# A change to a kernel

A Trainium2 kernel in raw Bass. Each change is traced through the code before it is run; then its result is given, and at the end why.

## The inputs

From the reference program:

~~~python
kernel_name = 'mk_adaln_d1_jaxref_r8_b235f4'
_drawn_inputs = setup_inputs
def setup_inputs(seed: int=0):
    np.random.seed(seed)
    _w = jnp.asarray
    def _L0_attn_setup():
        import jax, jax.numpy as jnp
        import numpy as np
        DIM = 128
        HEADS = 16
        DIM_HEAD = 64
        key = jax.random.key(seed)
        ks = jax.random.split(key, 6)
        inner = HEADS * DIM_HEAD
        s = lambda fan_in: 1.0 / np.sqrt(fan_in)
        return {'x': jax.random.normal(ks[0], (4, 512, DIM), dtype=jnp.float32), 'W_qkv': jax.random.normal(ks[1], (DIM, inner * 3), dtype=jnp.float32) * s(DIM), 'W_f': jax.random.normal(ks[2], (DIM_HEAD, DIM_HEAD), dtype=jnp.float32) * s(DIM_HEAD), 'b_f': jax.random.normal(ks[3], (DIM_HEAD,), dtype=jnp.float32) * 0.01, 'W_out': jax.random.normal(ks[4], (inner, DIM), dtype=jnp.float32) * s(inner), 'b_out': jax.random.normal(ks[5], (DIM,), dtype=jnp.float32) * 0.01}
    _L0_attn_in = _L0_attn_setup()
    def _L0_ffn_setup():
        import jax, jax.numpy as jnp
        import numpy as np
        D_MODEL = 128
        D_FFN = 256
        N_EXPERTS = 8
        TOP_K = 2
        B, S = (2, 256)
        LN_EPS = 1e-05
        key = jax.random.key(seed)
        ks = jax.random.split(key, 6)
        scale = 0.02
        x = jax.random.normal(ks[0], (B, S, D_MODEL), dtype=jnp.float32)
        w_router = jax.random.normal(ks[1], (N_EXPERTS, D_MODEL), dtype=jnp.float32) * scale
        w_gate = jax.random.normal(ks[2], (N_EXPERTS, D_FFN, D_MODEL), dtype=jnp.float32) * scale
        w_up = jax.random.normal(ks[3], (N_EXPERTS, D_FFN, D_MODEL), dtype=jnp.float32) * scale
        w_down = jax.random.normal(ks[4], (N_EXPERTS, D_MODEL, D_FFN), dtype=jnp.float32) * scale
        ln_gamma = jnp.ones((D_MODEL,), dtype=jnp.float32)
        ln_beta = jnp.zeros((D_MODEL,), dtype=jnp.float32)
        return {'x': x, 'w_router': w_router, 'w_gate': w_gate, 'w_up': w_up, 'w_down': w_down, 'ln_gamma': ln_gamma, 'ln_beta': ln_beta}
    _L0_ffn_in = _L0_ffn_setup()
    _L0_c = _w((lambda *s: np.random.randn(*s).astype(np.float32) * 0.05)(4, 128))
    _L0_wmod = _w((lambda *s: np.random.randn(*s).astype(np.float32) * 0.05)(128, 6 * 128) * 128 ** (-0.5))
    _d = {'L0_attn_x': _L0_attn_in['x'], 'L0_attn_W_qkv': _L0_attn_in['W_qkv'], 'L0_attn_W_f': _L0_attn_in['W_f'], 'L0_attn_b_f': _L0_attn_in['b_f'], 'L0_attn_W_out': _L0_attn_in['W_out'], 'L0_attn_b_out': _L0_attn_in['b_out'], 'L0_ffn_w_router': _L0_ffn_in['w_router'], 'L0_ffn_w_gate': _L0_ffn_in['w_gate'], 'L0_ffn_w_up': _L0_ffn_in['w_up'], 'L0_ffn_w_down': _L0_ffn_in['w_down'], 'L0_ffn_ln_gamma': _L0_ffn_in['ln_gamma'], 'L0_ffn_ln_beta': _L0_ffn_in['ln_beta'], 'L0_c': _L0_c, 'L0_wmod': _L0_wmod}
    _x0 = _d['L0_attn_x']
    _d['L0_attn_x'] = jax.random.normal(jax.random.fold_in(jax.random.key(seed), 1), (4, 1024, 128), dtype=_x0.dtype)
    del _x0
    return _d
def setup_inputs(seed=0):
    import zlib
    import numpy as np
    out = dict(_drawn_inputs(seed))
    spreads = {'L0_ffn_ln_gamma': (1.0, 0.2), 'L0_ffn_ln_beta': (0.0, 0.324)}
    factors = {'L0_attn_W_f': 3.586, 'L0_attn_b_f': 8.0, 'L0_attn_b_out': 4.715}
    for name, (base, spread) in spreads.items():
        noise = np.random.default_rng([zlib.crc32(name.encode()), seed]).standard_normal(out[name].shape)
        drawn = base * np.exp(spread * noise) if base else spread * noise
        out[name] = jnp.asarray(drawn.astype(out[name].dtype))
    for name, factor in factors.items():
        out[name] = (out[name] * factor).astype(out[name].dtype)
    return out
~~~

## The kernel

This version passes the check below. Parts that the changes do not touch are left out, as marked.

~~~python
from contextlib import ExitStack
import concourse.bass as bass
from concourse import mybir
ALU = mybir.AluOpType
ACT = mybir.ActivationFunctionType
F32 = mybir.dt.float32
F32R = mybir.dt.float32r
BF16 = mybir.dt.bfloat16
U32 = mybir.dt.uint32
AX_X = mybir.AxisListType.X
P = 128
def build_block(nc, x, wqkv, wf, bf, wout, bout, wrouter, wgate, wup, wdown, gamma, beta, cond, wmod, out):
    B, N, C = x.shape
    D = wf.shape[0]
    INNER = wout.shape[0]
    H = INNER // D
    E, F, _ = wgate.shape
    T = N // P
    G = T // 4
    NJ = INNER // P
    S = (2 * N + E * (P - 1)) // P
    NQ = (S + 3) // 4
    W = -(-S // 8)
    EPS = 1e-5
    BIG = 3.0e38
    assert C == P and D == 64 and H == 2 * NJ and F == 2 * P and T == 8 and E == 8 and G == 2
    ctx = ExitStack()
    with ctx:
        def sb(name, shape, dt=F32):
            return ctx.enter_context(nc.sbuf_tensor(name, shape, dt))
        def sem(name):
            return ctx.enter_context(nc.semaphore(name))
# ... lines 33 to 40 left out
        before = sb("before", [P, E, E])
        iota_s = sb("iota_s", [P, S, E])
        neg_half = sb("neg_half", [P, T])
        nothing = sb("nothing", [P, 1])
# ... lines 45 to 113 left out
        over = sb("over", [P, E, T])
        n_tiles = sb("n_tiles", [P, E])
        prior = sb("prior", [P, E, E])
# ... lines 117 to 143 left out
        bank = [ctx.enter_context(nc.psum_tensor(f"bank{i}", [P, 512], F32)) for i in range(8)]
        rows_in = nc.dram_tensor("rows_in", [S * P, P], F32, kind="Internal").ap()
        rows_out = nc.dram_tensor("rows_out", [S * P, P], F32, kind="Internal").ap()
# ... lines 147 to 163 left out
        sm = {n: sem(n) for n in names}
        hs_in = [sem(f"hs_in{q}") for q in range(NQ)]
        gathered = [sem(f"gathered{g}") for g in range(G)]
        Z = (0, 1, 4)
        MB = (6, 7, 2, 3)
        FT, HT, YB = 2, 3, 4
        SETUP_JOBS = 2 + 6 + 2 * B + 4 + 4 + E + 4
        def quad(q):
            return range(4 * q, min(4 * q + 4, S))
        block = ctx.enter_context(nc.Block())
        @block.sync
        def _(sp):
# ... lines 176 to 193 left out
            def load_x(b):
                at = bass.ds(b * (N * C), N * C)
                sp.dma_start(x_sb[:, :, :], x_flat[at].rearrange("(t p c) -> p t c", p=P, c=C)
                             ).then_inc(sm["x_in"], 16)
            def load_rows(b, dst):
                sp.wait_ge(sm["scattered"], b * (32 * T) + 32 * T)
                for q in range(NQ):
                    n = len(quad(q))
                    sp.dma_start(dst[:, 4 * q:4 * q + n, :],
                                 rows_in[4 * q * P:(4 * q + n) * P, :].rearrange("(s p) c -> p s c", p=P)
                                 ).then_inc(hs_in[q], 16)
            def store_rows(b):
                for q in range(NQ):
                    n = len(quad(q))
                    sp.wait_ge(sm["y_copied"], b * S + 4 * q + n)
                    sp.dma_start(rows_out[4 * q * P:(4 * q + n) * P, :].rearrange("(s p) c -> p s c", p=P),
                                 y_sb[:, 4 * q:4 * q + n, :]).then_inc(sm["y_stored"], 16)
            def store(b):
                at = bass.ds(b * (N * C), N * C)
                sp.wait_ge(sm["res_ready"], b + 1)
                sp.dma_start(out_flat[at].rearrange("(t p c) -> p t c", p=P, c=C), res[:, :, :]
                             ).then_inc(sm["stored"], 16)
            def load_again(b):
                sp.wait_ge(sm["x_used"], b + 2)
                load_x(b)
            def step(b, prev):
                sp.wait_ge(sm["x2_ready"], prev * G + G)
                load_x(b + 1)
                load_rows(prev, hs)
                load_again(b)
                store_rows(prev)
                store(prev)
# ... lines 226 to 242 left out
        def _(pool):
            n = [0]
            def link(ins):
                n[0] += 1
                ins.then_inc(pool_chain, 1)
                pool.wait_ge(pool_chain, n[0])
# ... lines 249 to 259 left out
            pool.memset(before[:, :, :], 1.0)
            link(pool.memset(iota_e[:, :, :], 0.0))
            def select(ap, compare, fill, base, pattern, per_row):
                link(pool.affine_select(out=ap, in_=ap, compare_op=compare, fill=fill, base=base,
                                        pattern=pattern, channel_multiplier=per_row))
            select(lower_bf[:, :], ALU.is_gt, 0.0, 0, [[1, P]], -1)
            sel_v = sel_f[:, :, :].rearrange("p j (s e) -> p j s e", s=2)
            for base in (0, -32):
                select(sel_v, ALU.not_equal, 1.0, base, [[-2, NJ], [-1, 2], [0, D]], 1)
            for s in range(2):
                select(head_mask[s * D:(s + 1) * D, :, :], ALU.not_equal, 1.0, -s, [[-2, NJ], [1, H]], 0)
            select(before[:, :, :], ALU.is_gt, 0.0, 0, [[1, E], [-1, E]], 0)
            pool.iota(iota_e[:, :, :], [[0, T], [1, E]], base=0, channel_multiplier=0,
                      allow_small_or_imprecise_dtypes=True)
            pool.iota(step128[:, :, :], [[0, E], [P, T]], base=0, channel_multiplier=0,
                      allow_small_or_imprecise_dtypes=True)
            link(pool.iota(iota_s[:, :, :], [[1, S], [0, E]], base=0, channel_multiplier=0,
                           allow_small_or_imprecise_dtypes=True))
            pool.memset(ones_col[:, :], 1.0).then_inc(const_ready, 1)
            def rsqrt(k, b):
                _, _, var_e, rstd, _ = norm_of[k]
                pool.wait_ge(sm[f"var{k}"], b + 1)
                pool.tensor_tensor(rstd[:, :], var_e[:, :], neg_half[:, :], ALU.pow).then_inc(sm[f"rstd{k}"], 1)
            def hold(name, value):
                pool.wait_ge(sm[name], value)
                pool.tensor_tensor(nothing[:, :], nothing[:, :], nothing[:, :], ALU.add).then_inc(held, 1)
            def sum_keys(b, routed=None, combined=None):
                if routed is not None:
                    rsqrt(2, routed)
                for t in range(1, T):
                    if t == 3 and combined is not None:
                        rsqrt(3, combined)
                    if t == 7 and combined is not None:
                        pool.wait_ge(sm["y_modulated"], combined + 1)
                        pool.tensor_tensor(res[:, :, :], y[:, :, :], res[:, :, :], ALU.add
                                           ).then_inc(sm["res_ready"], 1)
                    pool.wait_ge(sm["k_relu"], b * 2 * T + 2 * t + 2)
                    if t >= 2:
                        pool.wait_ge(sm["k_added"], b * (T - 1) + t - 1)
                    pool.tensor_tensor(k_sum[:, :], kf[:, 0, :] if t == 1 else k_sum[:, :], kf[:, t % 2, :],
                                       ALU.add).then_inc(sm["k_added"], 1)
            def scatter(b, end=0):
                if not (isinstance(b, int) and b == 0):
                    pool.wait_ge(held, 2 * B - 3 if end else b * 2)
                hold("route_ready", b + 1)
                for t in range(T):
                    for k in range(2):
                        at = slots_i[:, end, k * T + t:k * T + t + 1]
                        pool.indirect_dma_start(out=rows_in, out_offset=bass.IndirectOffsetOnAxis(at, 0),
                                                in_=h2[:, t, :], in_offset=None).then_inc(sm["scattered"], 16)
            def gather(b, end=0):
                pool.wait_ge(held, 2 * B - 1 if end else (2 * B - 2 if isinstance(b, int) else b * 2 + 1))
                hold("y_stored", b * (16 * NQ) + 16 * NQ)
                for t in range(T):
                    for k, y_k in enumerate((y1, y2)):
                        at = slots_i[:, end, k * T + t:k * T + t + 1]
                        pool.indirect_dma_start(out=y_k[:, t, :], out_offset=None, in_=rows_out,
                                                in_offset=bass.IndirectOffsetOnAxis(at, 0)
                                                ).then_inc(gathered[t // 4], 16)
            rsqrt(1, 0)
            pool.wait_ge(sm["stored"], 16)
            sum_keys(0)
            rsqrt(1, 1)
            sum_keys(1, 0)
            scatter(0)
            with pool.Fori(1, B - 1) as b:
                rsqrt(1, b + 1)
                gather(b - 1)
                sum_keys(b + 1, b, b - 1)
                scatter(b)
            rsqrt(2, B - 1)
            scatter(B - 1, 1)
            gather(B - 2)
            rsqrt(3, B - 2)
            pool.wait_ge(sm["y_taken"], (B - 1) * G)
            gather(B - 1, 1)
            rsqrt(3, B - 1)
        @block.scalar
        def _(act):
            act.dma_start(c_nat[:, :], cond).then_inc(in_cond, 16)
            act.dma_start(wmod_sb[:, :], wmod).then_inc(in_cond, 16)
            act.dma_start(wr_nat[:, :], wrouter).then_inc(in_cond, 16)
            act.dma_start(wg_nat, wgate.rearrange("e (k p) c -> p (e k) c", p=P)).then_inc(in_gu, 16)
            act.dma_start(wu_nat, wup.rearrange("e (k p) c -> p (e k) c", p=P)).then_inc(in_gu, 16)
            job = [0]
            def evac(dst):
                act.wait_ge(su_full, job[0] + 1)
                src = bank[job[0] % 8][:, 0:512]
                act.activation(dst, src, ACT.Copy).then_inc(su_act, 1)
                job[0] += 1
            act.wait_ge(su_full, 1)
            act.activation(wr_t[:, :], bank[0][:, 0:E], ACT.Copy)
            act.activation(c_t[:, :], bank[0][:, 16:16 + B], ACT.Silu).then_inc(su_act, 1)
            act.wait_ge(su_act, 1)
            for b in range(B):
                act.activation(c_b[:, b, :], c_t[:, b:b + 1].to_broadcast([P, P]), ACT.Copy).then_inc(c_wide, 1)
            job[0] = 1
            act.wait_ge(su_full, 2)
            act.activation(ga_col[:, :, 0], bank[1][:, 0:B], ACT.Copy).then_inc(su_act, 1)
            job[0] = 2
            for k in range(6):
                evac(wt[:, 4 * k:4 * k + 4, :])
            for k in range(2 * B):
                half = mod[:, (k // 2) * 768 + (k % 2) * 384:(k // 2) * 768 + (k % 2) * 384 + 384]
                act.wait_ge(su_full, job[0] + 1)
                act.activation(half, bank[job[0] % 8][:, 0:384], ACT.Copy).then_inc(su_act, 1)
                job[0] += 1
            for k in range(4):
                evac(wqk_hi[:, k // 2, (k % 2) * 512:(k % 2) * 512 + 512])
            for k in range(4):
                evac(vo[:, 4 * k:4 * k + 4, :])
            for e in range(E):
                evac(wgu_hi[:, e * 512:e * 512 + 512])
            for k in range(4):
                evac(wd[:, k * 512:k * 512 + 512])
            def transposed(b):
                for g in range(G):
                    act.wait_ge(sm["ht_full"], b * G + g + 1)
                    act.activation(ht_hi[:, g * 512:g * 512 + 512], bank[g][:, :], ACT.Copy).then_inc(sm["ht_act"], 1)
            def normalise(k, b, dst, src):
                _, _, _, rstd, shift_k = norm_of[k]
                act.wait_ge(sm[f"shift{k}"], b + 1)
                for t in range(T):
                    ins = act.activation(dst[:, t, :], src[:, t, :], ACT.Identity, scale=rstd[:, t:t + 1],
                                         bias=shift_k[:, t:t + 1])
                ins.then_inc(sm[f"normed{k}"], 1)
            def keys(b, routed=None, combined=None):
                for i in range(2 * T):
                    act.wait_ge(sm["k_biased"], b * 2 * T + i + 1)
                    half = kf[:, (i // 2) % 2, (i % 2) * 512:(i % 2) * 512 + 512]
                    act.activation(half, half, ACT.Relu).then_inc(sm["k_relu"], 1)
                    if routed is not None and i == 2 * 1 + 1:
                        normalise(2, routed, h2, x2)
                    if routed is not None and i == 2 * 4 + 1:
                        tokens_copied(routed)
                    if combined is not None and i == 2 * 4 + 1:
                        normalise(3, combined, y, y)
                    if routed is not None and i == 2 * 6 + 1:
                        gap_tanh(routed)
            def tokens_copied(b):
                for g in range(G):
                    act.wait_ge(sm["h2t_full"], b * G + g + 1)
                    act.activation(h2t[:, g * 512:g * 512 + 512], bank[6 + g][:, :], ACT.Copy
                                   ).then_inc(sm["h2t_copied"], 1)
            def gap_tanh(b):
                act.wait_ge(sm["gap_ready"], b + 1)
                act.activation(th[:, :], gap[:, :], ACT.Tanh, scale=0.5).then_inc(sm["tanh_done"], 1)
            def q_relu(b, g):
                for j in range(NJ):
                    i = NJ * g + j
                    act.wait_ge(sm["q_full"], b * G * NJ + i + 1)
                    act.activation(q_act[:, g, j, :], bank[Z[i % 3]][:, :], ACT.Relu, bias=bf_col[:, 0:1]
                                   ).then_inc(sm["q_ready"], 1)
            def norms(b, g):
                act.wait_ge(sm["norm_full"], b * G + g + 1)
                if g:
                    act.wait_ge(sm["normt_full"], b * G + g)
                act.activation(norm_sb[:, :], bank[5 - g][0:H, :], ACT.Copy).then_inc(sm["norm_copied"], 1)
            def recips(b, g):
                act.wait_ge(sm["rt_full"], b * G + g + 1)
                act.activation(r_parts[0:64, g, :], bank[6 + g][0:64, :], ACT.Copy).then_inc(sm["r_hi"], 1)
            def queries(b, combined=None):
                act.wait_ge(sm["g_done"], b * T + T)
                if combined is not None:
                    act.wait_ge(sm["res_ready"], combined + 1)
                for k in range(2):
                    act.activation(gt_sb[:, k * 512:k * 512 + 512], bank[2 + k][:, :], ACT.Copy
                                   ).then_inc(sm["gt_copied"], 1)
                q_relu(b, 0)
                for k in range(4):
                    act.wait_ge(sm["m_full"], b * 4 + k + 1)
                    mb = bank[MB[k]][:, :].rearrange("p (a s d) -> p a s d", a=2, s=2)
                    act.activation(m_sb[0:D, 2 * k:2 * k + 2, :], mb[0:D, :, 0, :], ACT.Copy)
                    act.activation(m_sb[D:P, 2 * k:2 * k + 2, :], mb[D:P, :, 1, :], ACT.Copy
                                   ).then_inc(sm["m_copied"], 1)
                q_relu(b, 1)
                norms(b, 0)
            def experts(b, during=None, routed=None, combined=None):
                def fhi(q):
                    w = len(quad(q)) * P
                    act.wait_ge(sm["ft_full"], b * NQ + q + 1)
                    if q >= 2:
                        act.wait_ge(sm["gu_full"], b * S + 4 * q - 4)
                    act.activation(hst_hi[:, q % 2, 0:w], bank[FT][:, 0:w], ACT.Copy).then_inc(sm["ft_hi"], 1)
                fhi(0)
                if during is not None:
                    norms(during, 1)
                    transposed(during + 1)
                for i in range(S + 1):
                    if i < S:
                        if i % 4 == 0 and i // 4 + 1 < NQ:
                            fhi(i // 4 + 1)
                        act.wait_ge(sm["gu_full"], b * S + i + 1)
                        if i >= 2:
                            act.wait_ge(sm["hid_ready"], b * S + i - 1)
                        act.activation(gate[:, i % 2, :], bank[i % 2][:, 0:F], ACT.Silu).then_inc(sm["silu_done"], 1)
                    if i >= 1:
                        act.wait_ge(sm["hidt_full"], b * S + i)
                        if i >= 3:
                            act.wait_ge(sm["y_full"], b * S + i - 2)
                        act.activation(hid_t[:, (i - 1) % 2, :], bank[HT][:, 0:F], ACT.Copy
                                       ).then_inc(sm["hidt_copied"], 1)
                    if during is not None and i in (2, 5):
                        recips(during, i // 5)
                    if routed is not None and i == 8:
                        tokens_copied(routed)
                    if routed is not None and i == 15:
                        gap_tanh(routed)
                    if combined is not None and i == 12:
                        for g in range(G):
                            weigh(combined, g)
            def weigh(b, g, end=0):
                act.wait_ge(sm["w_ready"], b + 1)
                act.wait_ge(gathered[g], b * (16 * T) + 16 * T)
                for t in range(4 * g, 4 * g + 4):
                    ins = act.activation(y[:, t, :], y1[:, t, :], ACT.Copy, scale=w1[:, end, t:t + 1])
                ins.then_inc(sm["y1_weighed"], 1)
            def attended(b, scattered=None, gathered_b=None):
                if scattered is not None:
                    act.wait_ge(sm["scattered"], scattered * (32 * T) + 32 * T)
                for g in range(G):
                    act.wait_ge(sm["out_done"], b * G * NJ + NJ * (g + 1))
                    act.activation(at_sb[:, g, :], bank[4 + g][:, :], ACT.Identity, scale=ga_now[:, 0:1],
                                   bias=ga_now[:, 1:2]).then_inc(sm["at_copied"], 1)
                    if gathered_b is not None:
                        weigh(gathered_b, g)
            transposed(0)
            keys(0)
            queries(0)
            norms(0, 1)
            recips(0, 0)
            recips(0, 1)
            transposed(1)
            attended(0)
            keys(1, 0)
            queries(1)
            with act.Fori(1, B - 1) as b:
                experts(b - 1, during=b)
                attended(b, b - 1, b - 1)
                keys(b + 1, b, b - 1)
                queries(b + 1, b - 1)
            norms(B - 1, 1)
            recips(B - 1, 0)
            recips(B - 1, 1)
            attended(B - 1, scattered=B - 2)
            experts(B - 2, routed=B - 1)
            experts(B - 1, combined=B - 2)
            act.wait_ge(sm["res_ready"], B - 1)
            for g in range(G):
                weigh(B - 1, g, 1)
        @block.vector
        def _(dve):
            n = [0]
            def link(ins):
                n[0] += 1
                ins.then_inc(dve_chain, 1)
                dve.wait_ge(dve_chain, n[0])
            def rows(ap2d, k=T):
                return ap2d.unsqueeze(1).to_broadcast([P, k, P])
            def modrow(b, k):
                return rows(mod[:, bass.ds(b * (6 * P) + k * P, P)])
            def statistics(k, src):
                stats, mv, var_e, _, _ = norm_of[k]
                for t in range(T):
                    ins = dve.bn_stats(stats[:, t, :], src[:, t, :])
                link(ins)
                for t in range(T):
                    ins = dve.bn_aggr(mv[:, t, :], stats[:, t, :])
                link(ins)
                dve.tensor_scalar(var_e[:, :], mv[:, :, 1], EPS, None, ALU.add).then_inc(sm[f"var{k}"], 1)
            def normalise(k, b, dst, src):
                _, mv, _, rstd, _ = norm_of[k]
                dve.wait_ge(sm[f"rstd{k}"], b + 1)
                for t in range(T):
                    ins = dve.tensor_scalar(dst[:, t, :], src[:, t, :], mv[:, t, 0:1], rstd[:, t:t + 1],
                                            ALU.subtract, ALU.mult)
                return ins
            dve.memset(wo_bd[:, :, :], 0.0).then_inc(wo_zeroed, 1)
            dve.memset(hs[:, :, :], 0.0).then_inc(hs_zeroed, 1)
            dve.wait_ge(const_ready, 1)
            dve.tensor_copy(sel[:, :, :], sel_f[:, :, :]).then_inc(sel_ready, 1)
            dve.wait_ge(sm["x_in"], 16)
# ... lines 542 to 546 left out
            def gate_of(v, sign):
                link(dve.tensor_scalar(sign, v, 0.0, 2.0, ALU.is_ge, ALU.mult))
                link(dve.tensor_scalar(sign, sign, -1.0, None, ALU.add))
                link(dve.tensor_tensor(v, v, sign, ALU.mult))
                link(dve.scalar_tensor_tensor(v, v, 0.25, sign, ALU.max, ALU.mult))
# ... lines 552 to 558 left out
            def rest(j, dst, hi):
                dve.wait_ge(su_act, j + 1)
                dve.tensor_tensor(dst, bank[j % 8][:, :], hi.bitcast(F32), ALU.subtract).then_inc(su_dve, 1)
# ... lines 562 to 577 left out
            def norm1(b):
                dve.wait_ge(sm["x_in"], b * 32)
                statistics(1, x_sb)
                normalise(1, b, h_sb, x_sb).then_inc(sm["x_used"], 1)
                dve.wait_ge(sm["x_used"], b + 1)
                link(dve.tensor_tensor(h_sb[:, :, :], h_sb[:, :, :], modrow(b, 1), ALU.mult))
                dve.tensor_tensor(h_sb[:, :, :], h_sb[:, :, :], modrow(b, 0), ALU.add).then_inc(sm["h_ready"], 1)
            def h_rest(b):
                for g in range(G):
                    dve.wait_ge(sm["ht_act"], b * G + g + 1)
                    o = g * 512
                    dve.tensor_tensor(ht_lo[:, o:o + 512], bank[g][:, :], ht_hi[:, o:o + 512].bitcast(F32),
                                      ALU.subtract).then_inc(sm["ht_dve"], 1)
            def wide(ap, k=E):
                return ap.unsqueeze(2).to_broadcast([P, ap.shape[1], k])
            def picks(b):
                dve.wait_ge(sm["logit_full"], b + 1)
                link(dve.tensor_copy(logit[:, :, :], bank[5][:, 0:T * E].rearrange("p (t e) -> p t e", e=E)))
                for top, pick in ((top1, pick1), (top2, pick2)):
                    link(dve.tensor_reduce(top[:, :], logit[:, :, :], AX_X, ALU.max))
                    link(dve.tensor_tensor(eq[:, :, :], logit[:, :, :], wide(top[:, :]), ALU.is_equal))
                    link(dve.scalar_tensor_tensor(code[:, :, :], eq[:, :, :], -float(E), iota_e[:, :, :],
                                                  ALU.mult, ALU.add))
                    link(dve.tensor_reduce(first[:, :], code[:, :, :], AX_X, ALU.min))
                    link(dve.tensor_tensor(pick[:, :, :], code[:, :, :], wide(first[:, :]), ALU.is_equal))
                    if top is top1:
                        link(dve.scalar_tensor_tensor(logit[:, :, :], pick[:, :, :], -BIG, logit[:, :, :],
                                                      ALU.mult, ALU.add))
                dve.tensor_tensor(picks_bf[:, T - 1:, :], pick1[:, :, :], pick2[:, :, :], ALU.add
                                  ).then_inc(sm["picks_ready"], 1)
                dve.tensor_tensor(gap[:, :], top2[:, :], top1[:, :], ALU.subtract).then_inc(sm["gap_ready"], 1)
            def route(b, end=0):
                dve.wait_ge(sm["rank_full"], b + 1)
                count = bank[6][:, 0:E].unsqueeze(2).to_broadcast([P, E, T])
                link(dve.tensor_tensor(over[:, :, :], count, step128[:, :, :], ALU.is_gt))
                link(dve.tensor_reduce(n_tiles[:, :], over[:, :, :], AX_X, ALU.add))
                link(dve.tensor_tensor(prior[:, :, :], before[:, :, :],
                                       n_tiles[:, :].unsqueeze(1).to_broadcast([P, E, E]), ALU.mult))
                link(dve.tensor_reduce(tile0[:, :], prior[:, :, :], AX_X, ALU.add))
                link(dve.scalar_tensor_tensor(slot[:, :, :], tile0[:, :].unsqueeze(1).to_broadcast([P, T, E]),
                                              float(P), bank[5][:, 64:128].rearrange("p (t e) -> p t e", e=E),
                                              ALU.mult, ALU.add))
                for k, pick in enumerate((pick1, pick2)):
                    link(dve.tensor_tensor(slot_p[:, :, :], slot[:, :, :], pick[:, :, :], ALU.mult))
                    link(dve.tensor_reduce(slots[:, k * T:(k + 1) * T], slot_p[:, :, :], AX_X, ALU.add))
                dve.tensor_copy(slots_i[:, end, :], slots[:, :]).then_inc(sm["route_ready"], 1)
                link(dve.tensor_tensor(tile1[:, :], tile0[:, :], n_tiles[:, :], ALU.add))
                link(dve.tensor_tensor(passed[:, :, :], tile1[:, :].unsqueeze(1).to_broadcast([P, S, E]),
                                       iota_s[:, :, :], ALU.is_le))
                link(dve.tensor_reduce(owner[:, 0:S], passed[:, :, :], AX_X, ALU.add))
                link(dve.scalar_tensor_tensor(coded[:, :, :], owner[:, :].rearrange("p (w k) -> p w k", k=8),
                                              float(E - 1), octal[:, :, :], ALU.min, ALU.mult))
                link(dve.tensor_reduce(owners[:, :], coded[:, :, :], AX_X, ALU.add))
                dve.tensor_copy(owners_i[:, end, :], owners[:, :]).then_inc(sm["owner_ready"], 1)
                dve.wait_ge(sm["tanh_done"], b + 1)
                dve.tensor_scalar(w2[:, end, :], th[:, :], 0.5, 0.5, ALU.mult, ALU.add)
                dve.tensor_scalar(w1[:, end, :], th[:, :], -0.5, 0.5, ALU.mult, ALU.add).then_inc(sm["w_ready"], 1)
            def shift(k, b):
                _, mv, _, rstd, shift_k = norm_of[k]
                dve.wait_ge(sm[f"rstd{k}"], b + 1)
                dve.scalar_tensor_tensor(shift_k[:, :], mv[:, :, 0], -1.0, rstd[:, :], ALU.mult, ALU.mult
                                         ).then_inc(sm[f"shift{k}"], 1)
            def norm2(b, part, src=x2):
                if part == 0:
                    dve.wait_ge(sm["x2_ready"], b * G + G)
                    statistics(2, src)
                else:
                    if part == 1:
                        link(normalise(2, b, h2, src))
                    else:
                        dve.wait_ge(sm["normed2"], b + 1)
                    link(dve.tensor_tensor(h2[:, :, :], h2[:, :, :], modrow(b, 4), ALU.mult))
                    dve.tensor_tensor(h2[:, :, :], h2[:, :, :], modrow(b, 3), ALU.add).then_inc(sm["h2_ready"], 1)
            def keys(b, routed=None, combined=None):
                bias = bf_row[:, :].unsqueeze(1).to_broadcast([P, 512 // D, D])
                for i in range(2 * T):
                    t = i // 2
                    if combined is not None and i == 1:
                        weigh(combined, halves=(1,))
                    dve.wait_ge(sm["k_full"], b * 2 * T + i + 1)
                    if i % 2 == 0 and t >= 2:
                        dve.wait_ge(sm["g_done"], b * T + t - 1)
                        dve.wait_ge(sm["k_added"], b * (T - 1) + max(1, t - 2))
                    dst = kf[:, t % 2, (i % 2) * 512:(i % 2) * 512 + 512]
                    dve.tensor_tensor(dst.rearrange("p (h d) -> p h d", d=D),
                                      bank[Z[i % 3]][:, :].rearrange("p (h d) -> p h d", d=D), bias, ALU.add
                                      ).then_inc(sm["k_biased"], 1)
                    if i % 2 and routed is not None:
                        if t == 0:
                            norm2(routed, 0)
                        elif t == 1:
                            shift(2, routed)
                        elif t == 2:
                            norm2(routed, 2)
                        elif t == 5:
                            picks(routed)
                        elif t == T - 1:
                            route(routed)
                    if i % 2 and combined is not None:
                        if t == 1:
                            statistics(3, y)
                        elif t == 3:
                            shift(3, combined)
                        elif t == 6:
                            dve.wait_ge(sm["normed3"], combined + 1)
                            dve.tensor_tensor(y[:, :, :], y[:, :, :], modrow(combined, 2), ALU.mult
                                              ).then_inc(sm["y_modulated"], 1)
            def queries(b):
                link(dve.tensor_copy(ga_now[:, :], ga_col[:, :, :].rearrange("p b k -> p (b k)")[:, bass.ds(b * 2, 2)]))
                dve.wait_ge(sm["ksum_full"], b + 1)
                dve.tensor_tensor(ks_bd[:, :, :], head_mask[:, :, :],
                                  bank[5][:, 0:NJ].unsqueeze(2).to_broadcast([P, NJ, H]), ALU.mult
                                  ).then_inc(sm["ks_ready"], 1)
            def recips(b, g):
                dve.wait_ge(sm["normt_full"], b * G + g + 1)
                link(dve.tensor_scalar(recip_in[:, :, :],
                                       bank[6 + g][:, 0:4 * H].rearrange("p (t h) -> p t h", h=H),
                                       1e-6, None, ALU.add))
                link(dve.reciprocal(recip[:, :, 0:H], recip_in[:, :, :]))
                dve.tensor_copy(recip[:, :, 32:32 + H], recip[:, :, 0:H]).then_inc(sm["r_ready"], 1)
            def recips_rest(b, g):
                dve.wait_ge(sm["r_hi"], b * G + g + 1)
                dve.tensor_tensor(r_parts[32:64, g, :], bank[6 + g][32:64, :], r_parts[32:64, g, :].bitcast(F32),
                                  ALU.subtract).then_inc(sm["r_lo"], 1)
            def experts(b, src=x2, end=0, during=None, routed=None, combined=None):
                def flo(q):
                    w = len(quad(q)) * P
                    dve.wait_ge(sm["ft_hi"], b * NQ + q + 1)
                    dve.tensor_tensor(hst_lo[:, q % 2, 0:w], bank[FT][:, 0:w],
                                      hst_hi[:, q % 2, 0:w].bitcast(F32), ALU.subtract).then_inc(sm["ft_lo"], 1)
                flo(0)
                if during is not None:
                    h_rest(during + 1)
                for i in range(S + 2):
                    if i < S:
                        if i % 4 == 0 and i // 4 + 1 < NQ:
                            flo(i // 4 + 1)
                        dve.wait_ge(sm["silu_done"], b * S + i + 1)
                        if i >= 2:
                            dve.wait_ge(sm["hidt_full"], b * S + i - 1)
                        dve.tensor_tensor(hid[:, i % 2, :], bank[i % 2][:, F:2 * F], gate[:, i % 2, :], ALU.mult
                                          ).then_inc(sm["hid_ready"], 1)
                    if i >= 2:
                        dve.wait_ge(sm["y_full"], b * S + i - 1)
                        if end and i == 2:
                            dve.wait_ge(sm["y_stored"], b * (16 * NQ))
                        dve.tensor_copy(y_sb[:, i - 2, :], bank[YB][:, 0:P]).then_inc(sm["y_copied"], 1)
                    if during is not None:
                        if i == 0:
                            recips(during, 0)
                        elif i == 2:
                            recips_rest(during, 0)
                        elif i == 3:
                            recips(during, 1)
                        elif i == 5:
                            recips_rest(during, 1)
                    if i == (20 if end else 8):
                        onto_x2(b, src)
                    if routed is not None:
                        if i == 0:
                            norm2(routed, 0, x2_end)
                        elif i == 2:
                            norm2(routed, 1, x2_end)
                        elif i == 10:
                            picks(routed)
                        elif i == 14:
                            route(routed, 1)
                    if combined is not None:
                        if i == 12:
                            weigh(combined)
                            statistics(3, y)
                        elif i == 14:
                            normalise_y(combined)
                            finish(combined)
            def onto_x2(b, src):
                dve.wait_ge(sm["stored"], b * 16 + 16)
                dve.tensor_tensor(res[:, :, :], src[:, :, :], modrow(b, 5), ALU.add)
            def weigh(b, end=0, halves=range(G)):
                dve.wait_ge(sm["w_ready"], b + 1)
                for g in halves:
                    dve.wait_ge(sm["y1_weighed"], b * G + g + 1)
                    dve.wait_ge(gathered[g], b * (16 * T) + 16 * T)
                    for t in range(4 * g, 4 * g + 4):
                        ins = dve.scalar_tensor_tensor(y[:, t, :], y2[:, t, :], w2[:, end, t:t + 1], y[:, t, :],
                                                       ALU.mult, ALU.add)
                    ins.then_inc(sm["y_taken"], 1)
                    dve.wait_ge(sm["y_taken"], b * G + g + 1)
            def normalise_y(b):
                link(normalise(3, b, y, y))
                link(dve.tensor_tensor(y[:, :, :], y[:, :, :], modrow(b, 2), ALU.mult))
            def finish(b):
                dve.tensor_tensor(res[:, :, :], y[:, :, :], res[:, :, :], ALU.add).then_inc(sm["res_ready"], 1)
            def attended(b, dst=x2, combined=None, end=False):
                for g in range(G):
                    for j in range(NJ):
                        i = NJ * g + j
                        if combined is not None and i == 13:
                            weigh(combined, halves=(0,))
                        dve.wait_ge(sm["rb_full"], b * G * NJ + i + 1)
                        if i >= 2:
                            dve.wait_ge(sm["out_done"], b * G * NJ + i - 1)
                        dve.tensor_tensor(qn[:, i % 2, :], bank[2 + i % 2][:, :], q_act[:, g, j, :], ALU.mult
                                          ).then_inc(sm["qn_ready"], 1)
                dve.wait_ge(sm["x_in"], 32 * B if end else b * 32 + 48)
                for g in range(G):
                    dve.wait_ge(sm["att_full"], b * G + g + 1)
                    dve.tensor_tensor(dst[:, 4 * g:4 * g + 4, :],
                                      bank[6 + g][:, :].rearrange("p (t c) -> p t c", c=P),
                                      x_sb[:, 4 * g:4 * g + 4, :], ALU.add).then_inc(sm["x2_ready"], 1)
            h_rest(0)
            keys(0)
            queries(0)
            norm1(1)
            recips(0, 0)
            recips_rest(0, 0)
            recips(0, 1)
            recips_rest(0, 1)
            h_rest(1)
            attended(0)
            keys(1, routed=0)
            queries(1)
            with dve.Fori(1, B - 1) as b:
                dve.sem_clear(dve_chain)
                n[0] = 0
                norm1(b + 1)
                experts(b - 1, during=b)
                attended(b, combined=b - 1)
                keys(b + 1, routed=b, combined=b - 1)
                queries(b + 1)
            dve.sem_clear(dve_chain)
            n[0] = 0
            recips(B - 1, 0)
            recips_rest(B - 1, 0)
            recips(B - 1, 1)
            recips_rest(B - 1, 1)
            attended(B - 1, dst=x2_end, end=True)
            experts(B - 2, routed=B - 1)
            experts(B - 1, src=x2_end, end=1, combined=B - 2)
            weigh(B - 1, 1)
            statistics(3, y)
            normalise_y(B - 1)
            finish(B - 1)
        @block.tensor
        def _(pe):
            job = [0]
            splits = []
            def take():
                k = job[0] - 8
                if k >= 0:
                    pe.wait_ge(su_act, k + 1)
                    if k in splits:
                        pe.wait_ge(su_dve, splits.index(k) + 1)
                job[0] += 1
                return bank[(job[0] - 1) % 8]
# ... lines 832 to 886 left out
            def product(dst, hi, lo, rhs_hi, rhs_lo):
                pe.matmul(dst, hi, rhs_hi, start=True, stop=False)
                pe.matmul(dst, hi, rhs_lo, start=False, stop=False)
                return pe.matmul(dst, lo, rhs_hi, start=False, stop=True)
            def transposes(b, ready, src, full, banks):
                pe.wait_ge(sm[ready], b + 1)
                for g in range(G):
                    for i in range(4):
                        ins = pe.transpose(bank[banks[g]][:, i * P:(i + 1) * P], src[:, 4 * g + i, :], ident[:, :])
                    ins.then_inc(sm[full], 1)
            def keys(b, routed=None):
                for t in range(T + 1):
                    if t < T:
                        for k in range(2):
# ... lines 901 to 904 left out
                            product(bank[Z[i % 3]][:, :], ht_hi[:, tok], ht_lo[:, tok], wqk_hi[:, 1, o],
                                    wqk_lo[:, 1, o]).then_inc(sm["k_full"], 1)
                    if routed is not None and t == 4:
                        transposes(routed, "h2_ready", h2, "h2t_full", (6, 7))
                    if routed is not None and t == 5:
                        logits(routed)
                    if routed is not None and t == 7:
                        ranks(routed)
                    if t >= 1:
# ... lines 914 to 917 left out
                        ins.then_inc(sm["g_done"], 1)
            def logits(b):
                pe.wait_ge(sm["h2t_copied"], b * G + G)
                for t in range(T):
                    ins = pe.matmul(bank[5][:, t * E:(t + 1) * E], h2t[:, t * P:(t + 1) * P], wr_t[:, :],
                                    start=True, stop=True)
                ins.then_inc(sm["logit_full"], 1)
            def ranks(b):
                pe.wait_ge(sm["picks_ready"], b + 1)
                rank = bank[5][:, 64:128]
                pe.matmul(rank, lower_bf[:, :], picks_bf[:, T - 1:, :], start=True, stop=False)
                for back in range(1, T):
                    pe.matmul(rank, ones_bf[:, :], picks_bf[:, T - 1 - back:2 * T - 1 - back, :], start=False,
                              stop=back == T - 1)
                for t in range(T):
                    ins = pe.matmul(bank[6][:, 0:E], ones_bf[:, :], picks_bf[:, T - 1 + t, :], start=t == 0,
                                    stop=t == T - 1)
                ins.then_inc(sm["rank_full"], 1)
            def q_features(b, g):
                for j in range(NJ):
                    i = NJ * g + j
                    if i >= 3:
                        pe.wait_ge(sm["q_ready"], b * G * NJ + i - 2)
                    f, tok = slice(j * P, (j + 1) * P), slice(g * 512, g * 512 + 512)
                    product(bank[Z[i % 3]][:, :], wqk_hi[:, 0, f], wqk_lo[:, 0, f], ht_hi[:, tok], ht_lo[:, tok]
                            ).then_inc(sm["q_full"], 1)
# ... lines 944 to 952 left out
            def norms_t(b, g):
                pe.wait_ge(sm["norm_copied"], b * G + g + 1)
                for i in range(4):
                    ins = pe.matmul(bank[6 + g][:, H * i:H * i + H], norm_sb[:, i * P:(i + 1) * P],
                                    ident[0:H, 0:H], start=True, stop=True)
                ins.then_inc(sm["normt_full"], 1)
            def recips_t(b, g):
                pe.wait_ge(sm["r_ready"], b * G + g + 1)
                pe.transpose(bank[6 + g][0:32, 0:P], recip[:, 0, 0:32], ident[:, :])
                for i in range(4):
                    ins = pe.transpose(bank[6 + g][0:64, i * P:(i + 1) * P], recip[:, i, :], ident[:, :])
                ins.then_inc(sm["rt_full"], 1)
# ... lines 965 to 995 left out
                        g, j = divmod(i - 1, NJ)
                        pe.wait_ge(sm["qn_ready"], b * G * NJ + i)
                        pe.matmul(bank[4 + g][:, :], m_sb[:, j, :], qn[:, (i - 1) % 2, :], start=j == 0,
                                  stop=j == NJ - 1).then_inc(sm["out_done"], 1)
                for g in range(G):
                    pe.wait_ge(sm["at_copied"], b * G + g + 1)
                    for i in range(4):
                        ins = pe.transpose(bank[6 + g][:, i * P:(i + 1) * P], at_sb[:, g, i * P:(i + 1) * P],
                                           ident[:, :])
                    ins.then_inc(sm["att_full"], 1)
            def next_tokens(b):
                transposes(b, "h_ready", h_sb, "ht_full", (0, 1))
            def experts(b, src=hs, end=0, during=None, routed=None):
                def experts_of(w):
                    return pe.value_load(owners_i[0:1, end, w:w + 1], min_val=0, max_val=E ** 8 - 1)
                def tokens_t(q):
                    pe.wait_ge(hs_in[q], b * 16 + 16)
                    if q >= 1:
                        pe.wait_ge(sm["ft_lo"], b * NQ + q)
                    for i, s in enumerate(quad(q)):
                        ins = pe.transpose(bank[FT][:, i * P:(i + 1) * P], src[:, s, :], ident[:, :])
                    ins.then_inc(sm["ft_full"], 1)
                pe.wait_ge(sm["owner_ready"], b + 1)
                tokens_t(0)
                word = experts_of(0)
                expert = {}
                if during is not None:
                    norms_t(during, 0)
                    next_tokens(during + 1)
                    pe.wait_ge(sm["ht_dve"], during * G + 2 * G)
                for i in range(S + 2):
                    if i < S:
                        if i % 4 == 0 and i // 4 + 1 < NQ:
                            pe.wait_ge(sm["ft_lo"], b * NQ + i // 4 + 1)
                            tokens_t(i // 4 + 1)
                        pe.wait_ge(sm["ft_lo"], b * NQ + i // 4 + 1)
                        if i >= 2:
                            pe.wait_ge(sm["hid_ready"], b * S + i - 1)
                        tok = slice((i % 4) * P, (i % 4 + 1) * P)
                        expert[i] = ((word >> (3 * (i % 8))) if i % 8 else word) & (E - 1)
                        cols = bass.ds(expert[i] * (2 * F), 2 * F)
                        product(bank[i % 2][:, :], hst_hi[:, (i // 4) % 2, tok], hst_lo[:, (i // 4) % 2, tok],
                                wgu_hi[:, cols], wgu_lo[:, cols]).then_inc(sm["gu_full"], 1)
                        if i % 8 == 7:
                            word = experts_of(i // 8 + 1)
                    if 1 <= i <= S:
                        k = i - 1
                        pe.wait_ge(sm["hid_ready"], b * S + k + 1)
                        if k >= 1:
                            pe.wait_ge(sm["hidt_copied"], b * S + k)
                        for f in range(2):
                            ins = pe.transpose(bank[HT][:, f * P:(f + 1) * P],
                                               hid[:, k % 2, f * P:(f + 1) * P], ident[:, :])
                        ins.then_inc(sm["hidt_full"], 1)
                    if i >= 2:
                        k = i - 2
                        pe.wait_ge(sm["hidt_copied"], b * S + k + 1)
                        if k >= 1:
                            pe.wait_ge(sm["y_copied"], b * S + k)
                        for f in range(2):
                            ins = pe.matmul(bank[YB][:, 0:P], hid_t[:, k % 2, f * P:(f + 1) * P],
                                            wd[:, bass.ds(expert[k] * (2 * P) + f * P, P)], start=f == 0, stop=f == 1)
                        ins.then_inc(sm["y_full"], 1)
                    if during is not None:
                        if i == 2:
                            recips_t(during, 0)
                        elif i == 3:
                            norms_t(during, 1)
                        elif i == 5:
                            recips_t(during, 1)
                    if routed is not None:
                        if i == 7:
                            transposes(routed, "h2_ready", h2, "h2t_full", (6, 7))
                        elif i == 9:
                            logits(routed)
                        elif i == 13:
                            ranks(routed)
                pe.wait_ge(sm["y_copied"], b * S + S)
            def reciprocals(b):
                norms_t(b, 0)
                recips_t(b, 0)
                norms_t(b, 1)
                recips_t(b, 1)
            next_tokens(0)
            pe.wait_ge(sm["ht_dve"], G)
            keys(0)
            queries(0)
            reciprocals(0)
            next_tokens(1)
            attend(0)
            pe.wait_ge(sm["ht_dve"], 2 * G)
            keys(1, 0)
            queries(1, 0)
            with pe.Fori(1, B - 1) as b:
                experts(b - 1, during=b)
                attend(b)
                keys(b + 1, b)
                queries(b + 1, b)
            reciprocals(B - 1)
            attend(B - 1)
            experts(B - 2, routed=B - 1)
            experts(B - 1, src=hs_end, end=1)
_INS = ['L0_attn_x', 'L0_attn_W_qkv', 'L0_attn_W_f', 'L0_attn_b_f', 'L0_attn_W_out', 'L0_attn_b_out',
        'L0_ffn_w_router', 'L0_ffn_w_gate', 'L0_ffn_w_up', 'L0_ffn_w_down', 'L0_ffn_ln_gamma', 'L0_ffn_ln_beta',
        'L0_c', 'L0_wmod']
def kernel(**inputs):
    import numpy as np
    import concourse.bacc as bacc
    from concourse import mybir as mb
    from concourse.bass_utils import run_bass_kernel_spmd
    nc = bacc.Bacc("TRN2", target_bir_lowering=False, num_devices=1)
    arrays, args = {}, []
    for name in _INS:
        a = np.ascontiguousarray(inputs[name])
        arrays[f"in_{name}"] = a
        args.append(nc.dram_tensor(f"in_{name}", a.shape, mb.dt.from_np(a.dtype), kind="ExternalInput").ap())
    shape = inputs['L0_attn_x'].shape
    args.append(nc.dram_tensor("out_x", shape, mb.dt.float32, kind="ExternalOutput").ap())
    build_block(nc, *args)
    r = run_bass_kernel_spmd(nc, [arrays], core_ids=[0])
    return r.results[0]["out_x"]
~~~

## The check

Each version is built for the chip and then run in the instruction-level simulator with its race detector on. The run must end, and the outputs must be finite and agree with the reference within bounds. A version can fail by a data race, a semaphore race, a deadlock, NaN or inf, wrong values, a read of memory that it has not written, or a refusal by the build. The simulator fills memory that was never written with NaN and refuses most reads of bytes that still belong to an earlier tile.

## Change 1, to the kernel above

~~~diff
--- before.py
+++ after.py
@@ -461,13 +461,12 @@
                                        ).then_inc(sm["hidt_copied"], 1)
                     if during is not None and i in (2, 5):
                         recips(during, i // 5)
-                    if routed is not None and i == 8:
+                    if routed is not None and i == 5:
                         tokens_copied(routed)
-                    if routed is not None and i == 15:
+                    if routed is not None and i == 9:
                         gap_tanh(routed)
-                    if combined is not None and i == 12:
-                        for g in range(G):
-                            weigh(combined, g)
+                    if combined is not None and i in (9, 10):
+                        weigh(combined, i - 9)
             def weigh(b, g, end=0):
                 act.wait_ge(sm["w_ready"], b + 1)
                 act.wait_ge(gathered[g], b * (16 * T) + 16 * T)
@@ -736,18 +735,20 @@
                     if routed is not None:
                         if i == 0:
                             norm2(routed, 0, x2_end)
-                        elif i == 2:
+                        elif i == 1:
                             norm2(routed, 1, x2_end)
+                        elif i == 7:
+                            picks(routed)
                         elif i == 10:
-                            picks(routed)
-                        elif i == 14:
                             route(routed, 1)
                     if combined is not None:
-                        if i == 12:
-                            weigh(combined)
+                        if i in (10, 11):
+                            weigh(combined, halves=(i - 10,))
+                        elif i == 12:
                             statistics(3, y)
                         elif i == 14:
                             normalise_y(combined)
+                        elif i == 16:
                             finish(combined)
             def onto_x2(b, src):
                 dve.wait_ge(sm["stored"], b * 16 + 16)
@@ -1064,11 +1065,11 @@
                         elif i == 5:
                             recips_t(during, 1)
                     if routed is not None:
-                        if i == 7:
+                        if i == 4:
                             transposes(routed, "h2_ready", h2, "h2t_full", (6, 7))
+                        elif i == 6:
+                            logits(routed)
                         elif i == 9:
-                            logits(routed)
-                        elif i == 13:
                             ranks(routed)
                 pe.wait_ge(sm["y_copied"], b * S + S)
             def reciprocals(b):
~~~

### Trace

**1. The hunks.**
- ACT `experts`: `tokens_copied` moves from i=8 to 5 (banks 6, 7, `h2t`). `gap_tanh` moves from 15 to 9 (`gap`, `th`). `weigh(combined, g)` moves from 12 (both halves) to 9 and 10 (`y`, `y1`, `w1`, `gathered`, `y1_weighed`).
- DVE `experts`: `norm2` part 1 moves from 2 to 1 (`h2`), `picks` from 10 to 7 (bank 5), `route` from 14 to 10 (banks 5, 6, `slots_i`, `owners_i`, `w1`, `w2`). `weigh` moves from 12 to 10 and 11, `statistics` stays at 12, `normalise_y` stays at 14, and `finish` moves from 14 to 16 (`res`).
- PE `experts`: `transposes` moves from 7 to 4, `logits` from 9 to 6, `ranks` from 13 to 9.

No operand shape or allocation changes, so no space sum is due.

**2. Constants.** B=4, T=8, G=2, E=8. S=(2048+1016)//128=23, NQ=6. Only two calls are altered: `experts(2, routed=3)` and `experts(3, end=1, combined=2)`. The calls in the hardware loop pass neither `routed` nor `combined`.

**3. `norm2` at DVE i=1: is `rstd2` available, and is `h2` free?** `statistics(2, x2_end)` at i=0 raises `var2` to 4. After its loop Pool runs `rsqrt(2, B - 1)` before the new scatter, so `rstd2` reaches 4. The old readers of `h2` include the scatters of block 2. ACT `attended(B - 1, scattered=B - 2)` waits `scattered` 3·256=768 before the copies that lead to `at_copied`, `att_full` and `x2_ready`. DVE waits on `x2_ready`, so the `h2` write follows the scatters. The earlier position loses none of this.

**4. PE i=4, ACT i=5, PE i=6.** `transposes` waits `h2_ready` 4, set at DVE i=1. DVE reaches that point with `hid(1)`, which needs nothing of PE step 4. Banks 6 and 7 were last read by DVE in `attended`, before `h2_ready`. At ACT i=5 the gate needs `gu(5)`, and the copy of transpose 4 needs PE step 5. Both follow `h2t_full`. At PE i=6, `hidT(5)` needs `hidt_copied` 5, which ACT step 5 posts before `tokens_copied`, and `y(4)` needs `y_copied` 4, posted at DVE step 5. `logits` then waits for both token copies. It writes bank 5, while the running experts use banks 0 to 4. Bank 5's attention output was copied before `att_full`. No cycle and no bank conflict.

**5. DVE i=7 and PE i=9.** DVE step 7 waits `y_full` 6 relative to the block, which is PE step 7, so `logits` is already issued. `picks` ends with `picks_ready` 4 and `gap_ready` 4. PE step 9 needs `hid(8)` from DVE step 8 and `y_copied` 7, also from step 8; both increments precede `onto_x2(2)` there. That call's wait `stored` 48 covers the initial increment and the stores of blocks 0 and 1. `ranks` writes bank 6 after `h2t_copied`, and bank 5 columns 64:128 after `picks_ready`, when the logit read is finished.

**6. ACT i=9 and DVE i=10.** ACT step 9 needs `hidT(8)`, issued by PE before `ranks`, then `gap_ready` from DVE step 7. `route(3, 1)` needs `rank_full` from PE 9 and `tanh_done` from ACT 9. Neither producer waits for DVE step 10. Its outputs go to index 1 of `slots_i`, `owners_i`, `w1` and `w2`, while PE still reads `owners_i` index 0. The old `th` was read by `route(2)`, earlier on DVE and before the new `gap_ready`.

**7. Does the earlier scatter overtake a read of `rows_in`?** `route_ready` 4 releases `scatter(3, 1)`, which writes `rows_in`. The loads of block 2 into `hs` read it. PE meets `hs_in[q]` in `tokens_t`: q=1 at i=0, q=2 at 4, q=3 at 8, q=4 at 12, q=5 at 16. Formerly `ranks` at 13 had q=0..4 behind it; now at 9 it has only q=0..3. So one PE wait, `hs_in[4]`, no longer precedes the scatter. The q=5 wait at 16 preceded it in neither version, although the destination is all of `rows_in`. For a full-range scatter, the clean result before requires another ordering for q=5. It may lie in the SP tail, which is left out. If the access is judged by the actual slots, roughly 20 tiles are used, q=5 (tiles 20..22) may be barely touched, and q=4 (16..19) would be newly exposed. This stays open. The Trainium skill's DMA page says DMAs on one queue are not ordered in completion, so queue position alone does not close it.

**8. `hs_in` and `hs_end`.** `load_rows(3)` adds to the same `hs_in[q]` that PE waits at 48 for. If SP places it after `store_rows(2)`, the latter's `y_copied` waits cover every `tokens_t`. The SP tail and the `hs_end` allocation are left out; no guess is made.

**9. `weigh` for block 2 in `experts(3)`.** At ACT i=9, `gathered[0]` 384 depends on `gather(2)`, which needs `y_stored` 288 and thus only tiles of `experts(2)`. Pool reaches it after `scatter(3, 1)`, already released. `y` was last read for block 1 by Pool's `res` add, and ACT waited `res_ready` 2 in `queries(b + 1, b - 1)`. DVE half 0 at i=10 needs `y1_weighed` 5 from ACT 9; half 1 at i=11 needs 6 from ACT 10. ACT 10 needs `hid_ready` 9, `hidT(9)` and `y(7)`, all reachable from DVE steps up to 9. `w1` and `w2` are read at index 0, written by `route(2)`. No cycle.

**10. Statistics through finish.** DVE waits `y_taken` 6 inside i=11, so `statistics` at 12 sees complete `y`. Pool answers with `rsqrt(3, 2)` before its `y_taken` wait and last gather; `normalise_y` at 14 receives `rstd3`. Its last multiply is linked, so `finish` at 16 reads completed `y`. `res` holds block 2's value from `onto_x2(2)`. `onto_x2(3)` comes at i=20 and waits `stored` 64, so it cannot overwrite `res` before store 2. `finish` at 16 still precedes that wait. ACT's final weigh waits `res_ready` 3, protecting `y`.

**11. Last gather.** Its `y_taken` 6 is met at DVE 11, after both engines read `y1` and `y2`, and `y_stored` 384 still gates `rows_out` reads. What keeps `store_rows(3)` behind `gather(2)` lies in the left-out SP tail; its DVE triggers do not move, and the gather's release only becomes earlier.

**12. Weighing.** Every moved handshake has its producer at the same or an earlier step, and `res`, `h2`, banks 5 to 7 and the indexed routing buffers are protected. The riskiest moved access is the scatter into `rows_in`, with the q=4 wait no longer ahead of it. The unmoved q=5 gap suggests an ordering independent of these steps, but no printed line proves it. The forecast is a pass, with a DRAM race as the main alternative.

Verdict before the run: it passes the check (chance of passing: 73 in 100).

### Result

The version failed with a data race.

~~~text
RaceCondition: Single-core race (core 0)
WRITE(rows_in) without proper synchronization with prior op READ(rows_in) that updates hs_in4 to 48, but this WRITE only waited on hs_in4 >= 32. Both are SDMA packets (numbered per (queue, engine) ring, over the whole run, in the order their producers registered them): prior is packets on HWDGE queue of SP (qSPDynamicHW) engines 0,1,2,3,4,5,6,7,8,9,10,11,12,13,14,15 (#51 on engine 0); current is packet #80 on SWDGE queue 0 (qPoolDynamic) engine 1: different DMA queues, and nothing but a waited semaphore orders packets across queues. Remedy: wait the earlier DMA's semaphore before issuing the l [cut]
Prior Instruction I-152 :  SP DMACopy out=[dt.float32@hs_set+2048:[[2944, 128], [128, 4], [1, 128]]] in=[dt.float32@rows_in_set+262144:[[128, 128], [16384, 4], [1, 128]]] queue=qSPDynamicHW mode=Copy oob_is_err=True cce_op=AluOpType.bypass single_packet=False ant_dge_precooked=True  update:S[hs_in4]+=16
Current Instruction I-524 :  PL DMACopy out=[dt.float32@rows_in_set:[[128, 2944], [1, 128]]] in=[dt.float32@arena_a_set+1024:[[2048, 128], [1, 128]], dt.uint32@slots_i_set+16:[[32, 128], [1, 1]], R[Pool_last_index_522]] queue=qPoolDynamic mode=Copy oob_is_err=True cce_op=AluOpType.bypass single_packet=False ant_dge_precooked=False  update:S[scattered]+=16
~~~

## Trying a fix

Step 7 found it: I-152 is `load_rows(2, hs)` for q=4, raising `hs_in4` to 48. I-524, from `scatter(B - 1, 1)`, inherits only 32 now that `ranks` runs at i=9. Pool itself must wait for every load; this also covers q=5. The remedy text is cut.

~~~diff
--- before.py
+++ after.py
@@ -302,4 +302,7 @@
                 if not (isinstance(b, int) and b == 0):
                     pool.wait_ge(held, 2 * B - 3 if end else b * 2)
+                if end:
+                    for q in range(NQ):
+                        pool.wait_ge(hs_in[q], 16 * b)
                 hold("route_ready", b + 1)
                 for t in range(T):
~~~

With b=3 each wait asks for 48, the completed load of block 2. Its six loads are issued together and need only `scattered` 768, so no cycle arises. The next increments come from loads that wait `scattered` 1024, hence after these waits, so no semaphore race follows. The in-loop scatters already follow all six PE waits. The remaining risk is a reuse in the omitted SP tail or the arena layout that this race hid. Chance of passing: 86 in 100.

The patched version passed the check.

The run confirms that Pool's waits on all six `hs_in` semaphores close the race and end without deadlock; it says nothing of a chip, where the patched version was not run. The patch cures the fault and keeps every moved line. It gives up only an overlap of the last scatter with block 2's unfinished loads. PE could wait before `ranks` instead. That later increments come from `load_rows(3)` rests on the left-out SP tail.

## Why change 1 failed

The deciding rule is on the Trainium skill's DMA page: a DMA's full completion semaphore, waited for, orders a dependent DMA. The load runs on SP's queue and the scatter on Pool's, and nothing else orders packets of different queues. Before the change, PE's `tokens_t(4)` wait at i=12 stood ahead of `ranks` at i=13, and Pool inherited it through `rank_full` and `route_ready`. The q=5 wait at i=16 never did. A chip can therefore overwrite rows before SP's DMA has read them, though SP issues that load right behind the one for q=3, whose completion the scatter does follow.

The trace in hindsight. Step 7 reached the place: "So one PE wait, `hs_in[4]`, no longer precedes the scatter." It then left the matter open, and step 12 turned the gap at q=5 into evidence for safety: "The unmoved q=5 gap suggests an ordering independent of these steps." Step 7 had itself named the alternative, judgement by actual slots. With 2048 picks over 8 experts, the tiles used number 16 to 23, so a clean q=5 may depend on the data, while at least part of tiles 16 to 19 is very likely used.

The printed code sufficed to see the risk. Inside `scatter` Pool waited only for `held` and `route_ready`, the `rsqrt` before it waits only for `var2`, and the only printed waits on `hs_in` were in `tokens_t`. SP's issue order gives Pool no completion order, so the wait lost at q=4 should have outweighed an unexplained clean q=5. The handshake counts in steps 3 to 6 and 9 to 11 hold, and the patched version passed with them unchanged.

To carry over. When a producer step such as `ranks` moves earlier on an engine, list the semaphore waits it used to stand behind, and check whether any access released by its result, a DMA's or an engine's, relied on one of them. A neighbouring gap that the checker did not report may be clean only for this input's indices, and closes nothing.
